# A change to a kernel

A Trainium2 kernel in raw Bass. Each change is traced through the code before it is run; then its result is given, and at the end why.

## The reference

~~~python
import numpy as np
import jax
import jax.numpy as jnp
def _softmax(x, axis=-1):
    return jax.nn.softmax(x, axis=axis)
def _gelu(x):
    return jax.nn.gelu(x, approximate=True)
def _silu(x):
    return jax.nn.silu(x)
def _sigmoid(x):
    return jax.nn.sigmoid(x)
def _layernorm(x, axis=-1, eps=1e-05):
    m = jnp.mean(x, axis=axis, keepdims=True)
    v = jnp.var(x, axis=axis, keepdims=True)
    return (x - m) / jnp.sqrt(v + eps)
def _scatter_add(tgt, idx, src, axis=0):
    return tgt.at[idx].add(src)
def _segment_sum(src, seg, n):
    return jax.ops.segment_sum(src, seg, n)
kernel_name = 'mk_rec_standalone_d1_rec_r8_7edb0b'
def setup_inputs(seed: int=0):
    np.random.seed(seed)
    _w = jnp.asarray
    def _rec_inputs():
        import jax
        import jax.numpy as jnp
        _rk = jax.random.key(seed)
        r_x = -0.000520686 + 1.00062 * jax.random.normal(jax.random.fold_in(_rk, 1), (512, 2, 1024), jnp.float32)
        return r_x
    r_x = _rec_inputs()
    def _L0_rec_setup():
        import jax, jax.numpy as jnp
        import numpy as np
        B, L, D, F = (1024, 2, 1024, 4096)
        key = jax.random.key(seed)
        k1, k2, k3 = jax.random.split(key, 3)
        scale = 1.0 / np.sqrt(D)
        x = jax.random.normal(k1, (B, L, D), dtype=jnp.float32)
        W_enc = jax.random.normal(k2, (L, D, F), dtype=jnp.float32) * scale
        b_enc = jnp.zeros((F,), dtype=jnp.float32)
        W_dec = jax.random.normal(k3, (L, F, D), dtype=jnp.float32) * scale
        b_dec = jnp.zeros((L, D), dtype=jnp.float32)
        return {'x': x, 'W_enc': W_enc, 'b_enc': b_enc, 'W_dec': W_dec, 'b_dec': b_dec}
    _L0_rec_all = _L0_rec_setup()
    _L0_rec_in = {k: v for k, v in _L0_rec_all.items() if k in ('W_enc', 'b_enc', 'W_dec', 'b_dec')}
    del _L0_rec_all
    return {'r_x': r_x, 'L0_rec_W_enc': _L0_rec_in['W_enc'], 'L0_rec_b_enc': _L0_rec_in['b_enc'], 'L0_rec_W_dec': _L0_rec_in['W_dec'], 'L0_rec_b_dec': _L0_rec_in['b_dec']}
def reference(r_x, L0_rec_W_enc, L0_rec_b_enc, L0_rec_W_dec, L0_rec_b_dec):
    import jax
    import jax.numpy as jnp
    def _L0_rec_ref(x, W_enc, b_enc, W_dec, b_dec):
        import jax, jax.numpy as jnp
        import numpy as np
        B, L, D, F = (1024, 2, 1024, 4096)
        f = jax.nn.relu(jnp.einsum('bld,ldf->bf', x, W_enc) + b_enc)
        x_hat = jnp.einsum('bf,lfd->bld', f, W_dec) + b_dec
        return x_hat
    y = _L0_rec_ref(r_x, L0_rec_W_enc, L0_rec_b_enc, L0_rec_W_dec, L0_rec_b_dec)
    return y
_drawn_inputs = setup_inputs
def setup_inputs(seed=0):
    import zlib
    import numpy as np
    out = dict(_drawn_inputs(seed))
    spreads = {'L0_rec_b_enc': (0.0, 0.1), 'L0_rec_b_dec': (0.0, 0.1)}
    factors = {}
    for name, (base, spread) in spreads.items():
        noise = np.random.default_rng([zlib.crc32(name.encode()), seed]).standard_normal(out[name].shape)
        drawn = base * np.exp(spread * noise) if base else spread * noise
        out[name] = jnp.asarray(drawn.astype(out[name].dtype))
    for name, factor in factors.items():
        out[name] = (out[name] * factor).astype(out[name].dtype)
    return out
~~~

## The kernel

This version passes the check below.

~~~python
from contextlib import ExitStack
import concourse.bass as bass
from concourse import mybir
def autoencoder_kernel(nc, xT, w_enc, b_enc, w_dec, b_dec, outT):
    F32 = mybir.dt.float32
    F32R = mybir.dt.float32r
    ACT = mybir.ActivationFunctionType
    ALU = mybir.AluOpType
    P = 128
    K, B = xT.shape
    LAYERS, F, D = w_dec.shape
    HB = B // 2
    C = 512
    PAIRS = 8
    RAW = 4
    WARM = 8
    assert LAYERS == 2 and K == 2 * PAIRS * P and B == 512 and D == 2 * C and F == 8 * C
    RUNS = [("enc1", True, 4, 0), ("enc2", False, 4, 0), ("dec1", False, 2, 0),
            ("dec2", True, 2, 0), ("dec3", True, 2, PAIRS), ("dec4", False, 2, PAIRS)]
    CHUNKS = [(r, kind, four, c, base) for r, (kind, four, n, base) in enumerate(RUNS) for c in range(n)]
    STEPS = len(CHUNKS) * PAIRS
    RUN_FIRST = [PAIRS * next(n for n, ch in enumerate(CHUNKS) if ch[0] == r) for r in range(len(RUNS))]
    RUN_LAST = [PAIRS * max(n for n, ch in enumerate(CHUNKS) if ch[0] == r) for r in range(len(RUNS))]
    FOUR = [CHUNKS[s // PAIRS][2] for s in range(STEPS)]
    BLOCKS = []
    for s in range(STEPS):
        before = BLOCKS[-1][1] if s else 0
        BLOCKS.append((before + 2, before + (4 if FOUR[s] else 3)))
    COPIES = {"enc1": 3, "enc2": 0, "dec1": 3, "dec2": 2, "dec3": 2, "dec4": 0}
    SUMS = {"enc1": 3, "enc2": 4, "dec1": 0, "dec2": 7, "dec3": 7, "dec4": 4}
    COPIED = [sum(COPIES[ch[1]] for ch in CHUNKS[:n]) for n in range(len(CHUNKS) + 1)]
    SUMMED = [sum(SUMS[ch[1]] for ch in CHUNKS[:n]) for n in range(len(CHUNKS) + 1)]
    FREES = {"enc1": [(True, 1), (True, 2), (True, 3), (False, 1)],
             "enc2": [(False, 2), (False, 3), (False, 4)],
             "dec4": [(False, 2), (False, 3), (False, 4)],
             "dec1": [(True, 1), (True, 2), (True, 3)],
             "dec2": [(True, 1), (True, 2), (False, 1), (False, 3)],
             "dec3": [(True, 1), (True, 2), (False, 1), (False, 3)]}
    def dve_sums_of(s):
        return 3 if FOUR[s] else 1
    W_SUMS = [0]
    for s in range(STEPS):
        W_SUMS.append(W_SUMS[-1] + dve_sums_of(s))
    TILE_STEP = [1, 2, 3, 4, 5, 5, 6, 6]
    TILED = [n for n, ch in enumerate(CHUNKS)
             if n and (CHUNKS[n - 1][1] == "enc2" or CHUNKS[n - 1][1] == "dec4")]
    def form_step(r, i):
        return i - 1 if r == 0 else RUN_LAST[r - 1] + i + 2
    FORMS_AT = {}
    for r in range(len(RUNS)):
        for i in range(PAIRS):
            FORMS_AT.setdefault(form_step(r, i), []).append((r, i))
    w_enc = w_enc.rearrange("l d (h f) -> (l d) h f", h=2)
    w_dec = w_dec.rearrange("l f d -> f l d")
    x_pairs = xT.rearrange("(h i p) b -> p i h b", h=2, p=P)
    with ExitStack() as ctx:
        def sbuf(name, shape, dt=F32):
            return ctx.enter_context(nc.sbuf_tensor(name, shape, dt))
        def sem(name):
            return ctx.enter_context(nc.semaphore(name))
        place = sbuf("place", [P, 76, HB])
        forms = sbuf("forms", [P, PAIRS, 2, 4, HB], F32R)
        w_raw = sbuf("w_raw", [P, RAW, 4 * C])
        w_split = sbuf("w_split", [P, 2, 2, 2, 2 * C], F32R)
        s_sum = sbuf("s_sum", [P, 2, HB])
        ident = sbuf("ident", [P, P])
        zeros = sbuf("zeros", [P, C], mybir.dt.bfloat16)
        b_enc_sb = sbuf("b_enc_sb", [P, F // P])
        b_dec_sb = sbuf("b_dec_sb", [P, LAYERS * D // P])
        sums = ctx.enter_context(nc.psum_tensor("sums", [P, 8, C], F32))
        w_loaded = [sem(f"w_loaded{s}") for s in range(RAW)]
        x_loaded = [sem(f"x_loaded{i}") for i in range(PAIRS + 1)]
        bias_loaded = sem("bias_loaded")
        zeros_set = sem("zeros_set")
        ident_set = sem("ident_set")
        w_sums_done = sem("w_sums_done")
        hi_done = sem("hi_done")
        lo_done = sem("lo_done")
        form_begun = sem("form_begun")
        form_summed = sem("form_summed")
        form_hi = sem("form_hi")
        form_lo = sem("form_lo")
        multiplied = sem("multiplied")
        copied = sem("copied")
        summed = sem("summed")
        transposed = sem("transposed")
        tile_out = sem("tile_out")
        tail_out = [sem("tail_out_act"), sem("tail_out_dve")]
        stored = sem("stored")
        T_PLACE = 72
        X_PLACE = [56, 60, 64, 68, 0, 4, T_PLACE, 48]
        X_AGAIN = 0
        def pair_place(r, i):
            if r < 2:
                return (X_AGAIN if r == 1 and i == PAIRS - 1 else X_PLACE[i]), 2
            q = i + RUNS[r][3]
            return (q // 4) * 16 + (q % 4) * 2, 8
        def whole(block):
            return place[:, block:block + 4, :].rearrange("p (m h) b -> p m (h b)", m=2)
        def out_place(n):
            _, kind, _, c, _ = CHUNKS[n]
            if kind in ("enc1", "enc2"):
                a, b = 8 * (1 + 2 * c), 8 * (2 + 2 * c)
                return a, b, a + 4, b + 4
            if c == 0:
                return 64, (T_PLACE if kind == "dec1" else 16), 20, 68
            return 0, 8, 12, 4
        U2, U3 = 24, 28
        OUT_PLACE = 32
        TAIL_BANK = [6, 7, 0, 1, 2, 3, 4, 5]
        def w_pos(s, p, n=1):
            return w_raw[:, s % RAW, p * C:(p + n) * C]
        def split(s, q, part):
            n = 2 if q == 0 or FOUR[s] else 1
            return w_split[:, s % 2, q, part, 0:n * C]
        def banks(p):
            return sums[:, 2 * p:2 * p + 2, :]
        def form_counts(r, i):
            return r * PAIRS + i + 1
        block = ctx.enter_context(nc.Block())
        @block.sync
        def _(sp):
            def load_w(s):
                _, kind, four, c, base = CHUNKS[s // PAIRS]
                i = s % PAIRS + base
                cols = slice(c * C, (c + 1) * C)
                w, half = (w_enc, PAIRS) if kind in ("enc1", "enc2") else (w_dec, 2 * PAIRS)
                if s >= RAW:
                    sp.wait_ge(lo_done, 2 * (s - RAW + 1))
                top, low = i * P, (half + i) * P
                if four:
                    sp.dma_start(w_pos(s, 0, 2).rearrange("p (h f) -> p h f", h=2),
                                 w[top:top + P, :, cols]).then_inc(w_loaded[s % RAW], 16)
                    sp.dma_start(w_pos(s, 2, 2).rearrange("p (h f) -> p h f", h=2),
                                 w[low:low + P, :, cols]).then_inc(w_loaded[s % RAW], 16)
                else:
                    sp.dma_start(w_pos(s, 0), w[top:top + P, 1, cols]).then_inc(w_loaded[s % RAW], 16)
                    sp.dma_start(w_pos(s, 1, 2).rearrange("p (h f) -> p h f", h=2),
                                 w[low:low + P, :, cols]).then_inc(w_loaded[s % RAW], 16)
            def load_x(i, block, loaded):
                sp.dma_start(whole(block), x_pairs[:, i, :, :]).then_inc(loaded, 16)
            def store(e):
                for t in range(8):
                    if e == 0:
                        sp.wait_ge(tile_out, 32 + t + 1)
                    else:
                        sp.wait_ge(tail_out[t % 2], t // 2 + 1)
                    row = (t // 4) * D + e * C + (t % 4) * P
                    src = OUT_PLACE + e * 16 + 2 * t
                    sp.dma_start(outT[row:row + P, :], place[:, src:src + 2, :]).then_inc(stored, 16)
            for s in range(RAW):
                load_x(s, X_PLACE[s], x_loaded[s])
                load_w(s)
            sp.dma_start(b_enc_sb[:], b_enc).then_inc(bias_loaded, 16)
            sp.dma_start(b_dec_sb[:], b_dec).then_inc(bias_loaded, 16)
            for s in range(RAW, PAIRS):
                load_x(s, X_PLACE[s], x_loaded[s])
                load_w(s)
            again = form_step(1, 4) + RAW
            for s in range(PAIRS, STEPS):
                load_w(s)
                if s == again:
                    sp.wait_ge(form_lo, form_counts(1, 4))
                    load_x(PAIRS - 1, X_AGAIN, x_loaded[PAIRS])
            store(0)
            store(1)
            sp.wait_ge(stored, 16 * 16)
        @block.gpsimd
        def _(pool):
            nc.gpsimd.memset(ident[:], 0.0).then_inc(ident_set, 1)
            pool.wait_ge(ident_set, 1)
            nc.gpsimd.affine_select(out=ident[:], in_=ident[:], compare_op=ALU.not_equal, fill=1.0,
                                    base=0, pattern=[[-1, P]], channel_multiplier=1).then_inc(ident_set, 1)
        @block.scalar
        def _(act):
            def hi(s, q):
                act.wait_ge(w_loaded[s % RAW], 32 * (s // RAW + 1))
                act.wait_ge(w_sums_done, W_SUMS[s + 1])
                if s >= 2:
                    act.wait_ge(multiplied, BLOCKS[s - 2][q])
                n = 2 if q == 0 or FOUR[s] else 1
                nc.scalar.copy(split(s, q, 0), w_pos(s, 2 * q, n)).then_inc(hi_done, 1)
            def form_his(r, i):
                at, kh = pair_place(r, i)
                if r < 2:
                    act.wait_ge(x_loaded[PAIRS if r == 1 and i == PAIRS - 1 else i], 16)
                else:
                    act.wait_ge(tile_out, 16 if r < 4 else 32)
                if r > 0:
                    act.wait_ge(multiplied, BLOCKS[RUN_LAST[r - 1] + i][1])
                if RUNS[r][1]:
                    nc.scalar.copy(forms[:, i, 0, 0:3:2, :],
                                   place[:, at:at + kh + 2:kh + 1, :]).then_inc(form_hi, 1)
                    act.wait_ge(form_summed, form_counts(r, i))
                    nc.scalar.copy(forms[:, i, 0, 1:4:2, :], s_sum[:]).then_inc(form_hi, 1)
                else:
                    nc.scalar.copy(forms[:, i, 0, 1, :], place[:, at + kh, :]).then_inc(form_hi, 1)
                    act.wait_ge(form_summed, form_counts(r, i))
                    nc.scalar.copy(forms[:, i, 0, 0:3:2, :], s_sum[:]).then_inc(form_hi, 1)
            def copy_out(n, k):
                kind = CHUNKS[n][1]
                y11, y12, y21, y22 = out_place(n)
                if kind == "enc1":
                    dst, p = [(y11, 0), (y12, 1), (y21, 2)][k]
                    if n >= 2:
                        act.wait_ge(form_lo, form_counts(0, 7) if n == 2 else form_counts(1, 3))
                elif kind == "dec1":
                    dst, p = [(y22, 0), (y11, 1), (y12, 2)][k]
                    if n == 8:
                        act.wait_ge(transposed, 32)
                    else:
                        act.wait_ge(form_lo, form_counts(3, 3))
                else:
                    dst, p = [(U2, 0), (U3, 1)][k]
                    act.wait_ge(form_lo, form_counts(3, PAIRS - 1))
                    act.wait_ge(summed, SUMMED[n])
                act.wait_ge(multiplied, BLOCKS[n * PAIRS + PAIRS - 1][0] - 2 + p + 1)
                nc.scalar.copy(whole(dst), banks(p)).then_inc(copied, 1)
            def tile(t):
                c, j = t // 8, t % 8
                act.wait_ge(transposed, t + 1)
                src = sums[:, 6 + t % 2, :]
                if c < 4:
                    if t == 0:
                        act.wait_ge(bias_loaded, 32)
                        act.wait_ge(form_lo, form_counts(1, PAIRS - 1))
                    at = 16 * c + 2 * j
                    col = (j // 4) * (F // P // 2) + c * 4 + j % 4
                    nc.scalar.activation(place[:, at:at + 2, :], src, ACT.Relu,
                                         bias=b_enc_sb[:, col:col + 1]).then_inc(tile_out, 1)
                else:
                    if t == 32:
                        act.wait_ge(form_lo, form_counts(5, PAIRS - 1))
                    at = OUT_PLACE + 2 * j
                    col = (j // 4) * (D // P) + j % 4
                    nc.scalar.activation(place[:, at:at + 2, :], src, ACT.Identity,
                                         bias=b_dec_sb[:, col:col + 1]).then_inc(tile_out, 1)
            form_his(0, 0)
            for s in range(STEPS):
                n, k = s // PAIRS, s % PAIRS
                hi(s, 0)
                if n and k == 1 and COPIES[CHUNKS[n - 1][1]] > 2:
                    copy_out(n - 1, 2)
                hi(s, 1)
                if n and k == 0 and COPIES[CHUNKS[n - 1][1]] > 1:
                    copy_out(n - 1, 0)
                    copy_out(n - 1, 1)
                for r, i in FORMS_AT.get(s, ()):
                    form_his(r, i)
                for m in TILED:
                    for j in range(8):
                        if s == m * PAIRS + TILE_STEP[j] + 2:
                            tile(TILED.index(m) * 8 + j)
            for j in range(8):
                if TILE_STEP[j] + 2 >= PAIRS:
                    tile(32 + j)
            for j in range(0, 8, 2):
                act.wait_ge(transposed, 40 + j + 1)
                at = OUT_PLACE + 16 + 2 * j
                col = (j // 4) * (D // P) + 4 + j % 4
                nc.scalar.activation(place[:, at:at + 2, :], sums[:, TAIL_BANK[j], :], ACT.Identity,
                                     bias=b_dec_sb[:, col:col + 1]).then_inc(tail_out[0], 1)
        @block.vector
        def _(dve):
            def add(out, a, b, op=ALU.add):
                return nc.vector.tensor_tensor(out, a, b, op)
            def w_sums(s):
                first = W_SUMS[s]
                dve.wait_ge(w_loaded[s % RAW], 32 * (s // RAW + 1))
                dst, src = (1, 0) if FOUR[s] else (0, 2)
                add(w_pos(s, dst), w_pos(s, dst), w_pos(s, src)).then_inc(w_sums_done, 1)
                if not FOUR[s]:
                    return
                dve.wait_ge(w_sums_done, first + 1)
                add(w_pos(s, 3), w_pos(s, 3), w_pos(s, 1)).then_inc(w_sums_done, 1)
                dve.wait_ge(w_sums_done, first + 2)
                add(w_pos(s, 2), w_pos(s, 2), w_pos(s, 3)).then_inc(w_sums_done, 1)
            def lo(s, q):
                dve.wait_ge(hi_done, 2 * s + q + 1)
                n = 2 if q == 0 or FOUR[s] else 1
                add(split(s, q, 1), w_pos(s, 2 * q, n), split(s, q, 0).bitcast(F32),
                    ALU.subtract).then_inc(lo_done, 1)
            def form_sums(r, i):
                at, kh = pair_place(r, i)
                if r < 2:
                    dve.wait_ge(x_loaded[PAIRS if r == 1 and i == PAIRS - 1 else i], 16)
                else:
                    dve.wait_ge(tile_out, 16 if r < 4 else 32)
                if r or i:
                    dve.wait_ge(form_lo, form_counts(r, i) - 1)
                if RUNS[r][1]:
                    add(s_sum[:, 0, :], place[:, at + kh + 1, :], place[:, at + 1, :],
                        ALU.subtract).then_inc(form_begun, 1)
                    dve.wait_ge(form_begun, form_counts(r, i))
                    add(s_sum[:, 1, :], s_sum[:, 0, :], place[:, at, :]).then_inc(form_summed, 1)
                else:
                    add(s_sum[:], place[:, at:at + kh + 1:kh, :], place[:, at + 1:at + kh + 2:kh, :],
                        ALU.subtract).then_inc(form_begun, 1)
                    dve.wait_ge(form_begun, form_counts(r, i))
                    add(s_sum[:, 1, :], s_sum[:, 1, :], s_sum[:, 0, :],
                        ALU.subtract).then_inc(form_summed, 1)
            def form_lo_direct(r, i):
                at, kh = pair_place(r, i)
                dve.wait_ge(form_hi, 2 * form_counts(r, i) - 1)
                if RUNS[r][1]:
                    add(forms[:, i, 1, 0:3:2, :], place[:, at:at + kh + 2:kh + 1, :],
                        forms[:, i, 0, 0:3:2, :].bitcast(F32), ALU.subtract)
                else:
                    add(forms[:, i, 1, 1, :], place[:, at + kh, :],
                        forms[:, i, 0, 1, :].bitcast(F32), ALU.subtract)
            def form_lo_sums(r, i):
                dve.wait_ge(form_hi, 2 * form_counts(r, i))
                which = slice(1, 4, 2) if RUNS[r][1] else slice(0, 3, 2)
                dve.wait_ge(form_summed, form_counts(r, i))
                add(forms[:, i, 1, which, :], s_sum[:], forms[:, i, 0, which, :].bitcast(F32),
                    ALU.subtract).then_inc(form_lo, 1)
            def take_out(n, k):
                kind = CHUNKS[n][1]
                y11, y12, y21, y22 = (whole(at) for at in out_place(n))
                u2, u3 = whole(U2), whole(U3)
                ready = BLOCKS[n * PAIRS + PAIRS - 1][0] - 2
                before = SUMMED[n]
                sub = ALU.subtract
                if k == 1 and before:
                    dve.wait_ge(summed, before)
                if kind == "enc1":
                    dve.wait_ge(copied, COPIED[n] + k)
                    if k == 1:
                        dve.wait_ge(multiplied, ready + 4)
                        op = add(y22, banks(3), y11, sub)
                    elif k == 2:
                        dve.wait_ge(summed, before + 1)
                        op = add(y12, y22, y12, sub)
                    else:
                        op = add(y21, y21, y22, sub)
                elif kind in ("enc2", "dec4"):
                    dve.wait_ge(multiplied, ready + (1 if k <= 2 else k - 1))
                    if k == 1:
                        op = add(y22, y12 if kind == "enc2" else y22, banks(0), sub)
                    elif k == 2:
                        op = add(y21, y21, banks(0))
                    elif k == 3:
                        op = add(y11, y11, banks(1))
                    else:
                        op = add(y12, y12, banks(2))
                else:
                    first = kind == "dec2"
                    if k == 1:
                        dve.wait_ge(copied, COPIED[n])
                        dve.wait_ge(multiplied, ready + 3)
                        op = add(y21, y22 if first else y21, banks(2))
                    elif k == 2:
                        dve.wait_ge(copied, COPIED[n + 1])
                        op = add(y11, y11, u2)
                    elif k == 3:
                        dve.wait_ge(multiplied, ready + 4)
                        op = add(u2, banks(3), u2, sub)
                    elif k == 4:
                        dve.wait_ge(summed, before + 3)
                        op = add(u3, u2, u3, sub)
                    elif k == 5:
                        op = add(y21, y21, u2, sub)
                    elif k == 6:
                        dve.wait_ge(summed, before + 4)
                        op = add(y12, u3, whole(out_place(n - 2)[1]) if first else y12)
                    else:
                        op = add(y22, u3, y22, sub if first else ALU.add)
                op.then_inc(summed, 1)
            nc.vector.memset(zeros[:], 0.0).then_inc(zeros_set, 1)
            form_sums(0, 0)
            w_sums(0)
            form_lo_direct(0, 0)
            form_lo_sums(0, 0)
            for s in range(STEPS):
                n, k = s // PAIRS, s % PAIRS
                kind = CHUNKS[n - 1][1] if n else None
                if k == 1 and kind in ("enc2", "dec4"):
                    for m in range(1, 5):
                        take_out(n - 1, m)
                if k == 1 and kind in ("dec2", "dec3"):
                    take_out(n - 1, 1)
                for r, i in FORMS_AT.get(s, ()):
                    form_sums(r, i)
                if s + 1 < STEPS:
                    w_sums(s + 1)
                lo(s, 0)
                if k == 1 and kind in ("dec2", "dec3"):
                    take_out(n - 1, 2)
                    take_out(n - 1, 3)
                if k == 1 and kind == "enc1":
                    take_out(n - 1, 1)
                lo(s, 1)
                for r, i in FORMS_AT.get(s, ()):
                    form_lo_direct(r, i)
                    form_lo_sums(r, i)
                if k == 1 and kind == "enc1":
                    take_out(n - 1, 2)
                    take_out(n - 1, 3)
                if k in (2, 3) and kind in ("dec2", "dec3"):
                    take_out(n - 1, 2 * k)
                    take_out(n - 1, 2 * k + 1)
            for m in range(1, 5):
                take_out(len(CHUNKS) - 1, m)
            for j in range(1, 8, 2):
                dve.wait_ge(transposed, 40 + j + 1)
                at = OUT_PLACE + 16 + 2 * j
                col = (j // 4) * (D // P) + 4 + j % 4
                nc.vector.tensor_scalar(place[:, at:at + 2, :], sums[:, TAIL_BANK[j], :],
                                        b_dec_sb[:, col:col + 1], None, ALU.add).then_inc(tail_out[1], 1)
        @block.tensor
        def _(pe):
            def multiply(s):
                n, k = s // PAIRS, s % PAIRS
                r, kind, four, c, _ = CHUNKS[n]
                if c == 0:
                    pe.wait_ge(form_lo, form_counts(r, k))
                for p in range(4 if four else 3):
                    q = p // 2
                    if p % 2 == 0:
                        pe.wait_ge(hi_done, 2 * s + q + 1)
                        pe.wait_ge(lo_done, 2 * s + q + 1)
                    if k == 0 and n > 0:
                        old = FREES[CHUNKS[n - 1][1]]
                        if p < len(old):
                            copy, number = old[p]
                            if copy:
                                pe.wait_ge(copied, COPIED[n - 1] + number)
                            else:
                                pe.wait_ge(summed, SUMMED[n - 1] + number)
                        elif kind == "dec2":
                            pe.wait_ge(tile_out, 32)
                    cols = slice((p % 2) * C, (p % 2 + 1) * C)
                    w_hi, w_lo = split(s, q, 0)[:, cols], split(s, q, 1)[:, cols]
                    for m in range(2):
                        out = sums[:, 2 * p + m, :]
                        v_hi = forms[:, k, 0, p, m * P:(m + 1) * P]
                        v_lo = forms[:, k, 1, p, m * P:(m + 1) * P]
                        nc.tensor.matmul(out, v_hi, w_hi, start=k == 0, stop=False)
                        nc.tensor.matmul(out, v_lo, w_hi, start=False, stop=False)
                        last = nc.tensor.matmul(out, v_hi, w_lo, start=False, stop=k == PAIRS - 1)
                    last.then_inc(multiplied, 1)
            def transpose(n, j, bank):
                y11, y12, y21, y22 = out_place(n)
                top, low = (y11, y21) if j < 4 else (y12, y22)
                for b in range(4):
                    at = (top if b < 2 else low) + (b % 2) * 2 + (j % 4) // 2
                    src = place[:, at, (j % 2) * P:(j % 2 + 1) * P]
                    last = nc.tensor.transpose(sums[:, bank, b * P:(b + 1) * P], src, ident[:])
                last.then_inc(transposed, 1)
            pe.wait_ge(zeros_set, 1)
            for _ in range(WARM):
                nc.tensor.matmul(sums[:, 7, :], zeros[:, 0:P], zeros[:], start=True, stop=True)
            for s in range(STEPS):
                n, k = s // PAIRS, s % PAIRS
                multiply(s)
                if n in TILED:
                    for j in range(8):
                        if TILE_STEP[j] == k:
                            t = TILED.index(n) * 8 + j
                            if t == 0:
                                pe.wait_ge(ident_set, 2)
                            if j == 0:
                                pe.wait_ge(summed, SUMMED[n])
                            if t >= 2:
                                pe.wait_ge(tile_out, t - 1)
                            transpose(n - 1, j, 6 + t % 2)
            n = len(CHUNKS) - 1
            for j in range(8):
                pe.wait_ge(summed, SUMMED[n] + (3 if j < 4 else 4))
                if j < 2:
                    pe.wait_ge(tile_out, 38 + j + 1)
                transpose(n, j, TAIL_BANK[j])
def kernel(r_x, L0_rec_W_enc, L0_rec_b_enc, L0_rec_W_dec, L0_rec_b_dec):
    import numpy as np
    import concourse.bacc as bacc
    from concourse.bass_utils import run_bass_kernel_spmd
    x, w_enc, b_enc, w_dec, b_dec = (np.asarray(a) for a in (
        r_x, L0_rec_W_enc, L0_rec_b_enc, L0_rec_W_dec, L0_rec_b_dec))
    batch, layers, width = x.shape
    arrays = {
        "xT": np.ascontiguousarray(x.reshape(batch, layers * width).T),
        "w_enc": np.ascontiguousarray(w_enc),
        "b_enc": np.ascontiguousarray(b_enc.reshape(-1, 128).T),
        "w_dec": np.ascontiguousarray(w_dec),
        "b_dec": np.ascontiguousarray(b_dec.reshape(-1, 128).T),
    }
    nc = bacc.Bacc("TRN2", target_bir_lowering=False, num_devices=1)
    args = [nc.dram_tensor(name, a.shape, mybir.dt.from_np(a.dtype), kind="ExternalInput").ap()
            for name, a in arrays.items()]
    out = nc.dram_tensor("outT", (layers * width, batch), mybir.dt.float32, kind="ExternalOutput").ap()
    autoencoder_kernel(nc, *args, out)
    result = run_bass_kernel_spmd(nc, [arrays], core_ids=[0])
    outT = result.results[0]["outT"]
    return np.ascontiguousarray(outT.T).reshape(batch, layers, width)
~~~

## The check

Each version is built for the chip and then run in the instruction-level simulator with its race detector on. The run must end, and the outputs must be finite and agree with the reference within bounds. A version can fail by a data race, a semaphore race, a deadlock, NaN or inf, wrong values, a read of memory that it has not written, or a refusal by the build. The simulator fills memory that was never written with NaN and refuses most reads of bytes that still belong to an earlier tile.

## Change 1, to the kernel above

~~~diff
--- before.py
+++ after.py
@@ -13,7 +13,7 @@
     C = 512
     PAIRS = 8
     RAW = 4
-    WARM = 8
+    WARM = 12
     assert LAYERS == 2 and K == 2 * PAIRS * P and B == 512 and D == 2 * C and F == 8 * C
     RUNS = [("enc1", True, 4, 0), ("enc2", False, 4, 0), ("dec1", False, 2, 0),
             ("dec2", True, 2, 0), ("dec3", True, 2, PAIRS), ("dec4", False, 2, PAIRS)]
@@ -70,6 +70,9 @@
         sums = ctx.enter_context(nc.psum_tensor("sums", [P, 8, C], F32))
         w_loaded = [sem(f"w_loaded{s}") for s in range(RAW)]
         x_loaded = [sem(f"x_loaded{i}") for i in range(PAIRS + 1)]
+        piece_loaded = [sem(f"piece_loaded{i}") for i in range(4)]
+        begun_hi = sem("begun_hi")
+        begun_lo = sem("begun_lo")
         bias_loaded = sem("bias_loaded")
         zeros_set = sem("zeros_set")
         ident_set = sem("ident_set")
@@ -148,7 +151,15 @@
                     row = (t // 4) * D + e * C + (t % 4) * P
                     src = OUT_PLACE + e * 16 + 2 * t
                     sp.dma_start(outT[row:row + P, :], place[:, src:src + 2, :]).then_inc(stored, 16)
-            for s in range(RAW):
+            first_x, first_w = whole(X_PLACE[0]), slice(0, C)
+            sp.dma_start(first_x[:, 0, :], x_pairs[:, 0, 0, :]).then_inc(piece_loaded[0], 16)
+            sp.dma_start(w_pos(0, 0), w_enc[0:P, 0, first_w]).then_inc(piece_loaded[1], 16)
+            sp.dma_start(first_x[:, 1, :], x_pairs[:, 0, 1, :]).then_inc(piece_loaded[2], 16)
+            sp.dma_start(w_pos(0, 1), w_enc[0:P, 1, first_w]).then_inc(piece_loaded[3], 16)
+            low = slice(PAIRS * P, (PAIRS + 1) * P)
+            sp.dma_start(w_pos(0, 3), w_enc[low, 1, first_w]).then_inc(w_loaded[0], 16)
+            sp.dma_start(w_pos(0, 2), w_enc[low, 0, first_w]).then_inc(w_loaded[0], 16)
+            for s in range(1, RAW):
                 load_x(s, X_PLACE[s], x_loaded[s])
                 load_w(s)
             sp.dma_start(b_enc_sb[:], b_enc).then_inc(bias_loaded, 16)
@@ -182,7 +193,9 @@
                 nc.scalar.copy(split(s, q, 0), w_pos(s, 2 * q, n)).then_inc(hi_done, 1)
             def form_his(r, i):
                 at, kh = pair_place(r, i)
-                if r < 2:
+                if r == 1 and i == 0:
+                    act.wait_ge(form_summed, form_counts(1, 0))
+                elif r < 2:
                     act.wait_ge(x_loaded[PAIRS if r == 1 and i == PAIRS - 1 else i], 16)
                 else:
                     act.wait_ge(tile_out, 16 if r < 4 else 32)
@@ -235,10 +248,21 @@
                     col = (j // 4) * (D // P) + j % 4
                     nc.scalar.activation(place[:, at:at + 2, :], src, ACT.Identity,
                                          bias=b_dec_sb[:, col:col + 1]).then_inc(tile_out, 1)
-            form_his(0, 0)
+            at, kh = pair_place(0, 0)
+            act.wait_ge(piece_loaded[0], 16)
+            nc.scalar.copy(forms[:, 0, 0, 0, :], place[:, at, :]).then_inc(begun_hi, 1)
+            act.wait_ge(piece_loaded[1], 16)
+            nc.scalar.copy(split(0, 0, 0)[:, 0:C], w_pos(0, 0)).then_inc(begun_hi, 1)
+            act.wait_ge(piece_loaded[2], 16)
+            nc.scalar.copy(forms[:, 0, 0, 2, :], place[:, at + kh + 1, :]).then_inc(form_hi, 1)
+            act.wait_ge(form_summed, 1)
+            nc.scalar.copy(forms[:, 0, 0, 1:4:2, :], s_sum[:]).then_inc(form_hi, 1)
+            act.wait_ge(w_sums_done, 1)
+            nc.scalar.copy(split(0, 0, 0)[:, C:2 * C], w_pos(0, 1)).then_inc(hi_done, 1)
             for s in range(STEPS):
                 n, k = s // PAIRS, s % PAIRS
-                hi(s, 0)
+                if s:
+                    hi(s, 0)
                 if n and k == 1 and COPIES[CHUNKS[n - 1][1]] > 2:
                     copy_out(n - 1, 2)
                 hi(s, 1)
@@ -283,7 +307,8 @@
             def form_sums(r, i):
                 at, kh = pair_place(r, i)
                 if r < 2:
-                    dve.wait_ge(x_loaded[PAIRS if r == 1 and i == PAIRS - 1 else i], 16)
+                    if r or i:
+                        dve.wait_ge(x_loaded[PAIRS if r == 1 and i == PAIRS - 1 else i], 16)
                 else:
                     dve.wait_ge(tile_out, 16 if r < 4 else 32)
                 if r or i:
@@ -334,7 +359,10 @@
                     else:
                         op = add(y21, y21, y22, sub)
                 elif kind in ("enc2", "dec4"):
-                    dve.wait_ge(multiplied, ready + (1 if k <= 2 else k - 1))
+                    if n < len(CHUNKS) - 1:
+                        dve.wait_ge(multiplied, ready + (1 if k <= 2 else k - 1))
+                    else:
+                        dve.wait_ge(multiplied, BLOCKS[STEPS - 3][1] + 2 * (1 if k <= 2 else k - 1))
                     if k == 1:
                         op = add(y22, y12 if kind == "enc2" else y22, banks(0), sub)
                     elif k == 2:
@@ -367,10 +395,29 @@
                         op = add(y22, u3, y22, sub if first else ALU.add)
                 op.then_inc(summed, 1)
             nc.vector.memset(zeros[:], 0.0).then_inc(zeros_set, 1)
+            at, kh = pair_place(0, 0)
+            dve.wait_ge(begun_hi, 1)
+            add(forms[:, 0, 1, 0, :], place[:, at, :], forms[:, 0, 0, 0, :].bitcast(F32),
+                ALU.subtract).then_inc(begun_lo, 1)
+            dve.wait_ge(begun_hi, 2)
+            add(split(0, 0, 1)[:, 0:C], w_pos(0, 0), split(0, 0, 0)[:, 0:C].bitcast(F32),
+                ALU.subtract).then_inc(begun_lo, 1)
+            dve.wait_ge(piece_loaded[2], 16)
             form_sums(0, 0)
-            w_sums(0)
-            form_lo_direct(0, 0)
+            dve.wait_ge(piece_loaded[3], 16)
+            add(w_pos(0, 1), w_pos(0, 1), w_pos(0, 0)).then_inc(w_sums_done, 1)
+            dve.wait_ge(form_hi, 1)
+            add(forms[:, 0, 1, 2, :], place[:, at + kh + 1, :], forms[:, 0, 0, 2, :].bitcast(F32),
+                ALU.subtract)
             form_lo_sums(0, 0)
+            dve.wait_ge(hi_done, 1)
+            add(split(0, 0, 1)[:, C:2 * C], w_pos(0, 1), split(0, 0, 0)[:, C:2 * C].bitcast(F32),
+                ALU.subtract).then_inc(lo_done, 1)
+            dve.wait_ge(w_loaded[0], 32)
+            dve.wait_ge(w_sums_done, 1)
+            add(w_pos(0, 3), w_pos(0, 3), w_pos(0, 1)).then_inc(w_sums_done, 1)
+            dve.wait_ge(w_sums_done, 2)
+            add(w_pos(0, 2), w_pos(0, 2), w_pos(0, 3)).then_inc(w_sums_done, 1)
             for s in range(STEPS):
                 n, k = s // PAIRS, s % PAIRS
                 kind = CHUNKS[n - 1][1] if n else None
@@ -383,7 +430,8 @@
                     form_sums(r, i)
                 if s + 1 < STEPS:
                     w_sums(s + 1)
-                lo(s, 0)
+                if s:
+                    lo(s, 0)
                 if k == 1 and kind in ("dec2", "dec3"):
                     take_out(n - 1, 2)
                     take_out(n - 1, 3)
@@ -409,14 +457,19 @@
                                         b_dec_sb[:, col:col + 1], None, ALU.add).then_inc(tail_out[1], 1)
         @block.tensor
         def _(pe):
-            def multiply(s):
+            def multiply(s, products):
                 n, k = s // PAIRS, s % PAIRS
                 r, kind, four, c, _ = CHUNKS[n]
-                if c == 0:
+                if c == 0 and s > 0:
                     pe.wait_ge(form_lo, form_counts(r, k))
-                for p in range(4 if four else 3):
+                for p in products:
                     q = p // 2
-                    if p % 2 == 0:
+                    if s == 0 and p == 0:
+                        pe.wait_ge(begun_lo, 2)
+                    elif s == 0 and p == 1:
+                        pe.wait_ge(form_lo, 1)
+                        pe.wait_ge(lo_done, 1)
+                    elif p % 2 == 0:
                         pe.wait_ge(hi_done, 2 * s + q + 1)
                         pe.wait_ge(lo_done, 2 * s + q + 1)
                     if k == 0 and n > 0:
@@ -452,7 +505,11 @@
                 nc.tensor.matmul(sums[:, 7, :], zeros[:, 0:P], zeros[:], start=True, stop=True)
             for s in range(STEPS):
                 n, k = s // PAIRS, s % PAIRS
-                multiply(s)
+                if s < STEPS - 2:
+                    multiply(s, range(4 if FOUR[s] else 3))
+                elif s == STEPS - 2:
+                    multiply(s, [0])
+                    multiply(s + 1, [0])
                 if n in TILED:
                     for j in range(8):
                         if TILE_STEP[j] == k:
@@ -465,7 +522,12 @@
                                 pe.wait_ge(tile_out, t - 1)
                             transpose(n - 1, j, 6 + t % 2)
             n = len(CHUNKS) - 1
+            multiply(STEPS - 2, [1])
+            multiply(STEPS - 1, [1])
+            multiply(STEPS - 2, [2])
             for j in range(8):
+                if j == 4:
+                    multiply(STEPS - 1, [2])
                 pe.wait_ge(summed, SUMMED[n] + (3 if j < 4 else 4))
                 if j < 2:
                     pe.wait_ge(tile_out, 38 + j + 1)
~~~

### Trace

1. The hunks in order.
 - WARM goes from 8 to 12: warm-up matmuls into bank 7.
 - New semaphores: `piece_loaded[0..3]`, `begun_hi`, `begun_lo`.
 - SP: pair 0 of x (place rows 56-59) and step 0's weights (w_raw slot 0) are loaded by six DMAs, and the old loop becomes `range(1, RAW)`.
 - ACT `form_his`: (1, 0) waits on `form_summed`.
 - ACT start-up: five copies replace `form_his(0, 0)` and `hi(0, 0)`.
 - DVE `form_sums`: the x wait is skipped for r = i = 0.
 - DVE `take_out`: a new `multiplied` threshold for the last chunk.
 - DVE start-up: subtractions and sums are done in pieces, and `lo(0, 0)` is skipped.
 - PE: `multiply(s, products)` has step 0 waits of its own, and steps 126 and 127 are interleaved through the tail.

2. Warm-up. Twelve matmuls of zeros [P,128] by [P,512] write bank 7 with start=True, after `zeros_set` reaches 1. Step 0's p = 3, m = 1 later writes bank 7 with start at k = 0 on the same engine. The Trainium skill's TensorE page on matmul and the clock gate states that MATMULs start and complete in program order. This closes.

3. Layout of the pieces. `whole(56)` is [P, 2, 512]. Index 0 covers rows 56-57 and index 1 rows 58-59, matching `x_pairs[:, 0, h, :]`. With `at, kh = 56, 2`, forms 0 and 2 need rows 56 and 59. Row 56 comes from piece 0 and row 59 from piece 2. Weight positions 0, 1 are halves h = 0, 1 of rows 0:128, and positions 2, 3 are halves 0, 1 of rows 1024:1152. The old load placed them the same way. Shapes agree.

4. Does the start-up read anything before it lands? ACT reads row 56 after `piece_loaded[0]` and w_pos(0,0) after `piece_loaded[1]`. DVE reads both after `begun_hi` 1 and 2, which carry those waits. `form_sums(0, 0)` reads rows 59, 57 and 56, covered by `piece_loaded[2]` and by `begun_hi`. `add(w_pos(0, 1), ...)` follows `piece_loaded[3]`. Positions 2 and 3 follow `w_loaded[0]` at 32, from two DMAs of 16. Every read has a wait behind it.

5. Counts at start-up. `w_sums_done` ends at 3 = W_SUMS[1]. `hi_done` gets 1 from the new copy and 2 from `hi(0, 1)`. `lo_done` gets 1 and then 2 from `lo(0, 1)`. `form_hi` is 2, `form_summed` 1 and `form_lo` 1. PE p = 0 takes `begun_lo` 2, covering form 0 and the first 512 columns. p = 1 takes `form_lo` 1 and `lo_done` 1, covering all the forms and the second half. p = 2 takes `hi_done` 2 and `lo_done` 2.
 Does any start-up wait form a circle? ACT reaches `form_hi` 1, then needs `form_summed` 1, which DVE gives without `form_hi`. DVE then gives `w_sums_done` 1 and waits for `form_hi` 2, which needs only `form_summed`. ACT then gives `hi_done` 1. No circle stands here.

6. Slot reuse. Step 4's load into slot 0 waits for `lo_done` 2. DVE reached that after both `begun_hi` waits, `hi_done` 2 and its sums. `hi(2, 0)` waits for `multiplied` 2, after p = 1 of step 0. Slot 0's next load brings `w_loaded[0]` to 64, as `32 * (4 // 4 + 1)` asks. These hold.

7. The x semaphores. Who now increments `x_loaded[0]`? The former increment was `load_x(s, X_PLACE[s], x_loaded[s])` at s = 0. The loops are now `range(1, RAW)`, giving indices 1, 2, 3, and `range(RAW, PAIRS)`, giving 4..7. The extra load increments `x_loaded[PAIRS]`, index 8. The six new DMAs increment `piece_loaded` and `w_loaded[0]` only. So `x_loaded[0]` stays at 0 for the whole run.

8. Who waits on it? On ACT, `form_his(0, 0)` is no longer called, and `form_his(1, 0)` takes the new branch `act.wait_ge(form_summed, form_counts(1, 0))`, that is 9. On DVE, `form_sums` has `if r or i: dve.wait_ge(x_loaded[PAIRS if r == 1 and i == PAIRS - 1 else i], 16)`. For (0, 0) it is skipped, for (0, 1) the index is 1, and for (1, 7) it is 8. For (1, 0), `r or i` is true and the index expression gives i = 0, so DVE waits for `x_loaded[0]` to be at least 16.

9. Is that call reached? RUN_LAST[0] is 8 * 3 = 24, so `form_step(1, 0)` = 24 + 0 + 2 = 26 and FORMS_AT[26] holds (1, 0). DVE calls `form_sums(1, 0)` at s = 26, before `w_sums(27)` and `lo(26, 0)`. Its queue stops there, with `form_summed` at 8 and `lo_done` at 52. ACT at s = 26 copies both halves and then waits for `form_summed` 9. PE at step 26 needs `lo_done` 53. SP's load for step 30 needs `lo_done` 2 * 27 = 54. All four stay blocked, and no other queue can raise `x_loaded[0]`.

10. The end of the kernel, briefly. With T = BLOCKS[125][1], the order is 126p0, 127p0, 126p1, 127p1, 126p2, 127p2. Thresholds T+2, T+4 and T+6 therefore cover both steps' products. Loop transposes 38 and 39 need `tile_out` 37 and 38, from tiles 36 and 37 at ACT's s = 127, which need only `hi(127, q)` and `transposed` 37 and 38. Tail transposes j < 4 need three sums, at T+4, before the last p = 2. The j ≥ 4 ones need T+6 after it. That reordering is consistent.

11. Weighing. Steps before 26 show ordered accesses and matching counts, so no earlier race stands out. The wait on a semaphore that lost its only increment is met on every schedule at DVE step 26, and the end of the kernel is never reached. The forecast is a hang: the DVE wait for `x_loaded[0]` in `form_sums(1, 0)` holds up ACT, PE and SP.

Verdict before the run: it deadlocks (chance of passing: 2 in 100).

### Result

The version deadlocked.

~~~text
DeadlockException: Deadlock detected!
simulate(): machine quiescent with 29 timeline(s) still parked — deadlock:
  core 0 I-152: parked on SemWait { wait: SyncWait { sync_type: semaphore, id: 124, ant_name: Some("lo_done"), wait_mode: sem_ge_imm, wait_value: Some(54), wait_reg: None }, receive_overhead_ns: 0 }
  core 0 I-2295: parked on SemWait { wait: SyncWait { sync_type: semaphore, id: 104, ant_name: Some("x_loaded0"), wait_mode: sem_ge_imm, wait_value: Some(16), wait_reg: None }, receive_overhead_ns: 11 }
  core 0 I-4344: parked on SemWait { wait: SyncWait { sync_type: semaphore, id: 124, ant_name: Some("lo_done"), wait_mode: sem_ge_imm, wait_value: Some(53), wait_reg: None }, receive_overhead_ns: 29 }
  core 0 I-7154: parked on SemWait { wait: SyncWait { sync_type: semaphore, id: 96, ant_name: Some("barrier_Pool_Activation_PE_DVE_SP_gather"), wait_mode: sem_ge_imm, wait_value: Some(4), wait_reg: None }, receive_overhead_ns: 8 }
  core 0 I-758: parked on
~~~

## Trying a fix

Steps 7 to 9 of the trace found this. I-2295 is DVE's wait for `x_loaded0` at 16 in `form_sums(1, 0)`; I-4344 waits for `lo_done` 53 and I-152 for 54, matching PE step 26 and SP's load for step 30. The message is cut after I-758.

~~~diff
--- before.py
+++ after.py
@@ -308,5 +308,5 @@
                 at, kh = pair_place(r, i)
                 if r < 2:
-                    if r or i:
+                    if i:
                         dve.wait_ge(x_loaded[PAIRS if r == 1 and i == PAIRS - 1 else i], 16)
                 else:
~~~

With `if i:`, pair 0 waits on no `x_loaded` in either encoder run. DVE has already passed `begun_hi` 1, which carries `piece_loaded[0]`, and `piece_loaded[2]`, so rows 56 to 59 have landed before `form_sums(1, 0)`; no other write reaches them until `form_lo` 12. Pairs 1 to 7 keep their waits. The main risk is a second fault in the reordered tail, which never ran, though its thresholds T+2, T+4 and T+6 recount correctly. Chance of passing: 93 in 100.

The patched version passed the check.

The run confirms that the program now ends with no race and with values within bounds, tail included; it was not run on a chip. The patch cures the fault: `if i:` drops a wait for a count that nothing raises, while `begun_hi` and `piece_loaded[2]`, already passed, cover the data. It adds no order and gives up no part of the change. `x_loaded[0]` stays allocated but unused. No other wait needs mending. The start-up and tail hunks were not tested alone.

## Why change 1 failed

The rule comes from the code and the message: a wait needs increments that reach its value. Before the change, `load_x(0, X_PLACE[0], x_loaded[0])` supplied the 16 that both encoder runs waited for.

A chip would hang too (not run): the Trainium skill's page on debugging hangs lists unsatisfiable semaphore waits as a cause.

The trace in hindsight. The forecast was right. Steps 7 and 8 decided it: the lost increment, then the surviving wait reached with index 0. Step 9's recount also holds: the message prints two of its counts. The failing run confirms the stop at step 26 but never reached the tail order of step 10. The patched version keeps the tail lines and the start-up order of steps 4 and 5 unchanged, and its pass agrees with those steps.

To carry over. When a change splits a load and moves its completion onto new semaphores, list every later wait on the old semaphore, including those reached through a computed index in a later run, and check that some increment still reaches each value.
